# Tail of the mixture-of-experts sum: where the last two routed experts are accumulated, and the final turn back to token rows

A Trainium2 kernel in raw Bass, reviewed for correctness before it was run.

## The reference

~~~python
import numpy as np
import jax
import jax.numpy as jnp
def _softmax(x, axis=-1):
    return jax.nn.softmax(x, axis=axis)
def _gelu(x):
    return jax.nn.gelu(x, approximate=True)
def _silu(x):
    return jax.nn.silu(x)
def _sigmoid(x):
    return jax.nn.sigmoid(x)
def _layernorm(x, axis=-1, eps=1e-05):
    m = jnp.mean(x, axis=axis, keepdims=True)
    v = jnp.var(x, axis=axis, keepdims=True)
    return (x - m) / jnp.sqrt(v + eps)
def _scatter_add(tgt, idx, src, axis=0):
    return tgt.at[idx].add(src)
def _segment_sum(src, seg, n):
    return jax.ops.segment_sum(src, seg, n)
kernel_name = 'mk_decoder_preln_d1_seqx_r8_90b70a'
def setup_inputs(seed: int=0):
    np.random.seed(seed)
    _w = jnp.asarray
    def _rec_inputs():
        import jax
        import jax.numpy as jnp
        _rk = jax.random.key(seed)
        x = -0.0003929 + 0.9999 * jax.random.normal(jax.random.fold_in(_rk, 1), (8, 56, 128), jnp.float32)
        _lenS = 56 - jax.random.randint(jax.random.fold_in(_rk, 7), (8,), 0, max(1, 56 // 4) + 1, jnp.int32)
        _lenS2 = 1500 - jax.random.randint(jax.random.fold_in(_rk, 8), (8,), 0, max(1, 1500 // 4) + 1, jnp.int32)
        _ctx_1024P = jax.random.normal(jax.random.fold_in(_rk, 11), (8, 16, 128), jnp.float32)
        _ctx_1024c = jax.random.dirichlet(jax.random.fold_in(_rk, 511), 0.3 * jnp.ones((16,), jnp.float32), (8, 1500))
        _ctx_1024t = jnp.einsum('bsk,bkd->bsd', _ctx_1024c, _ctx_1024P)
        _ctx_1024t = _ctx_1024t * jax.lax.rsqrt(jnp.mean(jnp.square(_ctx_1024t)) + 1e-12) * 0.953939
        ctx_1024 = 2.81802e-05 + 1.00001 * (_ctx_1024t + 0.3 * jax.random.normal(jax.random.fold_in(_rk, 611), (8, 1500, 128), jnp.float32))
        return (x, ctx_1024)
    x, ctx_1024 = _rec_inputs()
    def _L0_attn_setup():
        import jax, jax.numpy as jnp
        import numpy as np
        N_EMBD = 128
        N_HEAD = 16
        HEAD_DIM = N_EMBD // N_HEAD
        KV_RANK = 32
        Q_RANK = 64
        ROPE_DIM = 32
        B, T = (2, 256)
        EPS = 1e-06
        def _rope_tables(T, dim):
            inv_freq = 1.0 / 10000.0 ** (np.arange(0, dim, 2, dtype=np.float32) / dim)
            t = np.arange(T, dtype=np.float32)
            freqs = np.outer(t, inv_freq)
            emb = np.concatenate([freqs, freqs], -1)
            return (jnp.asarray(np.cos(emb)), jnp.asarray(np.sin(emb)))
        def _apply_rope(x, cos, sin):
            d2 = x.shape[-1] // 2
            x1, x2 = (x[..., :d2], x[..., d2:])
            rot = jnp.concatenate([-x2, x1], axis=-1)
            return x * cos[None, None, :, :] + rot * sin[None, None, :, :]
        key = jax.random.key(seed)
        ks = jax.random.split(key, 10)
        def w(k, fan_in, fan_out):
            return jax.random.normal(k, (fan_in, fan_out), dtype=jnp.float32) * fan_in ** (-0.5)
        return {'x': jax.random.normal(ks[0], (B, T, N_EMBD), dtype=jnp.float32), 'W_kv': w(ks[1], N_EMBD, KV_RANK), 'g_kv': jnp.ones((KV_RANK,), dtype=jnp.float32), 'W_kdec': w(ks[2], KV_RANK, N_HEAD * HEAD_DIM), 'W_vdec': w(ks[3], KV_RANK, N_HEAD * HEAD_DIM), 'W_q': w(ks[4], N_EMBD, Q_RANK), 'W_qdec': w(ks[5], Q_RANK, N_HEAD * HEAD_DIM), 'W_krope': w(ks[6], N_EMBD, N_HEAD * ROPE_DIM), 'W_qrope': w(ks[7], Q_RANK, N_HEAD * ROPE_DIM), 'W_o': w(ks[8], N_HEAD * HEAD_DIM, N_EMBD)}
    _L0_attn_all = _L0_attn_setup()
    _L0_attn_in = {k: v for k, v in _L0_attn_all.items() if k in ('W_kv', 'g_kv', 'W_kdec', 'W_vdec', 'W_q', 'W_qdec', 'W_krope', 'W_qrope', 'W_o')}
    del _L0_attn_all
    def _L0_xattn_setup():
        import jax, jax.numpy as jnp
        import numpy as np
        import math
        B, L, D = (4, 512, 128)
        M = 32
        EPS = 1e-06
        key = jax.random.key(seed)
        kq, kk, kv, kp = jax.random.split(key, 4)
        Q = jax.random.normal(kq, (B, L, D), dtype=jnp.float32)
        K = jax.random.normal(kk, (B, L, D), dtype=jnp.float32)
        V = jax.random.normal(kv, (B, L, D), dtype=jnp.float32)
        projection = jax.random.normal(kp, (M, D), dtype=jnp.float32)
        return {'Q': Q, 'K': K, 'V': V, 'projection': projection}
    _L0_xattn_all = _L0_xattn_setup()
    _L0_xattn_in = {k: v for k, v in _L0_xattn_all.items() if k in ('projection',)}
    del _L0_xattn_all
    def _L0_ffn_setup():
        import jax, jax.numpy as jnp
        import numpy as np
        B, T, D, H, E, TOPK = (2, 256, 128, 512, 8, 2)
        def sq_relu(x):
            return jnp.square(jax.nn.relu(x))
        key = jax.random.key(seed)
        ks = jax.random.split(key, 6)
        s = 0.02
        return {'x': jax.random.normal(ks[0], (B, T, D), dtype=jnp.float32), 'W_router': jax.random.normal(ks[1], (D, E), dtype=jnp.float32) * s, 'W_up': jax.random.normal(ks[2], (E, D, H), dtype=jnp.float32) * s, 'W_down': jax.random.normal(ks[3], (E, H, D), dtype=jnp.float32) * s, 'W_sh_up': jax.random.normal(ks[4], (D, H), dtype=jnp.float32) * s, 'W_sh_down': jax.random.normal(ks[5], (H, D), dtype=jnp.float32) * s}
    _L0_ffn_all = _L0_ffn_setup()
    _L0_ffn_in = {k: v for k, v in _L0_ffn_all.items() if k in ('W_router', 'W_up', 'W_down', 'W_sh_up', 'W_sh_down')}
    del _L0_ffn_all
    return {'x': x, 'ctx_1024': ctx_1024, 'L0_attn_W_kv': _L0_attn_in['W_kv'], 'L0_attn_g_kv': _L0_attn_in['g_kv'], 'L0_attn_W_kdec': _L0_attn_in['W_kdec'], 'L0_attn_W_vdec': _L0_attn_in['W_vdec'], 'L0_attn_W_q': _L0_attn_in['W_q'], 'L0_attn_W_qdec': _L0_attn_in['W_qdec'], 'L0_attn_W_krope': _L0_attn_in['W_krope'], 'L0_attn_W_qrope': _L0_attn_in['W_qrope'], 'L0_attn_W_o': _L0_attn_in['W_o'], 'L0_xattn_projection': _L0_xattn_in['projection'], 'L0_ffn_W_router': _L0_ffn_in['W_router'], 'L0_ffn_W_up': _L0_ffn_in['W_up'], 'L0_ffn_W_down': _L0_ffn_in['W_down'], 'L0_ffn_W_sh_up': _L0_ffn_in['W_sh_up'], 'L0_ffn_W_sh_down': _L0_ffn_in['W_sh_down']}
def reference(x, ctx_1024, L0_attn_W_kv, L0_attn_g_kv, L0_attn_W_kdec, L0_attn_W_vdec, L0_attn_W_q, L0_attn_W_qdec, L0_attn_W_krope, L0_attn_W_qrope, L0_attn_W_o, L0_xattn_projection, L0_ffn_W_router, L0_ffn_W_up, L0_ffn_W_down, L0_ffn_W_sh_up, L0_ffn_W_sh_down):
    import jax
    import jax.numpy as jnp
    def _L0_attn_ref(x, W_kv, g_kv, W_kdec, W_vdec, W_q, W_qdec, W_krope, W_qrope, W_o):
        import jax, jax.numpy as jnp
        import numpy as np
        N_EMBD = 128
        N_HEAD = 16
        HEAD_DIM = N_EMBD // N_HEAD
        KV_RANK = 32
        Q_RANK = 64
        ROPE_DIM = 32
        B, T = (2, 256)
        EPS = 1e-06
        def _rope_tables(T, dim):
            inv_freq = 1.0 / 10000.0 ** (np.arange(0, dim, 2, dtype=np.float32) / dim)
            t = np.arange(T, dtype=np.float32)
            freqs = np.outer(t, inv_freq)
            emb = np.concatenate([freqs, freqs], -1)
            return (jnp.asarray(np.cos(emb)), jnp.asarray(np.sin(emb)))
        def _apply_rope(x, cos, sin):
            d2 = x.shape[-1] // 2
            x1, x2 = (x[..., :d2], x[..., d2:])
            rot = jnp.concatenate([-x2, x1], axis=-1)
            return x * cos[None, None, :, :] + rot * sin[None, None, :, :]
        Bx, Tx, C = x.shape
        kv_c = x @ W_kv
        kv_c = kv_c * jax.lax.rsqrt(jnp.mean(kv_c * kv_c, axis=-1, keepdims=True) + EPS) * g_kv
        q_c = x @ W_q
        def heads(y, d):
            return y.reshape(Bx, Tx, N_HEAD, d).transpose(0, 2, 1, 3)
        k_content = heads(kv_c @ W_kdec, HEAD_DIM)
        v = heads(kv_c @ W_vdec, HEAD_DIM)
        q_content = heads(q_c @ W_qdec, HEAD_DIM)
        k_rope = heads(x @ W_krope, ROPE_DIM)
        q_rope = heads(q_c @ W_qrope, ROPE_DIM)
        cos, sin = _rope_tables(Tx, ROPE_DIM)
        q_rope = _apply_rope(q_rope, cos, sin)
        k_rope = _apply_rope(k_rope, cos, sin)
        q = jnp.concatenate([q_content, q_rope], axis=-1)
        k = jnp.concatenate([k_content, k_rope], axis=-1)
        scale = 1.0 / jnp.sqrt(jnp.float32(q.shape[-1]))
        scores = jnp.einsum('bhqd,bhkd->bhqk', q, k) * scale
        causal = jnp.tril(jnp.ones((Tx, Tx), dtype=bool))
        scores = jnp.where(causal[None, None], scores, jnp.float32(-jnp.inf))
        attn = jax.nn.softmax(scores, axis=-1)
        out = jnp.einsum('bhqk,bhkd->bhqd', attn, v)
        out = out.transpose(0, 2, 1, 3).reshape(Bx, Tx, N_HEAD * HEAD_DIM)
        return out @ W_o
    def _L0_xattn_ref(Q, K, V, projection):
        import jax, jax.numpy as jnp
        import numpy as np
        import math
        B, L, D = (4, 512, 128)
        M = 32
        EPS = 1e-06
        d_model = Q.shape[-1]
        m = projection.shape[0]
        inv_sqrt_d = 1.0 / math.sqrt(d_model)
        rf_q = jnp.exp(jnp.einsum('bld,md->blm', Q * inv_sqrt_d, projection)) / math.sqrt(m)
        rf_k = jnp.exp(jnp.einsum('bld,md->blm', K * inv_sqrt_d, projection))
        KV = jnp.einsum('blm,bld->bmd', rf_k, V)
        Z = jnp.sum(rf_k, axis=1)
        out = jnp.einsum('blm,bmd->bld', rf_q, KV)
        normalizer = jnp.einsum('blm,bm->bl', rf_q, Z) + EPS
        return out / normalizer[..., None]
    def _L0_ffn_ref(x, W_router, W_up, W_down, W_sh_up, W_sh_down):
        import jax, jax.numpy as jnp
        import numpy as np
        B, T, D, H, E, TOPK = (2, 256, 128, 512, 8, 2)
        def sq_relu(x):
            return jnp.square(jax.nn.relu(x))
        Bb, Tt, Dd = x.shape
        x_flat = x.reshape(-1, Dd)
        N = x_flat.shape[0]
        logits = x_flat @ W_router
        probs = jax.nn.sigmoid(logits)
        topk_probs, topk_idx = jax.lax.top_k(probs, TOPK)
        topk_probs = topk_probs / (jnp.sum(topk_probs, axis=-1, keepdims=True) + 1e-06)
        combine = jnp.zeros((N, E), dtype=x.dtype).at[jnp.arange(N)[:, None], topk_idx].add(topk_probs)
        out = sq_relu(x_flat @ W_sh_up) @ W_sh_down
        for e in range(E):
            h = sq_relu(x_flat @ W_up[e])
            out = out + combine[:, e:e + 1] * (h @ W_down[e])
        return out.reshape(Bb, Tt, Dd)
    x = x + _L0_attn_ref(_layernorm(x, axis=-1), L0_attn_W_kv, L0_attn_g_kv, L0_attn_W_kdec, L0_attn_W_vdec, L0_attn_W_q, L0_attn_W_qdec, L0_attn_W_krope, L0_attn_W_qrope, L0_attn_W_o)
    x = x + _L0_xattn_ref(_layernorm(x, axis=-1), ctx_1024, ctx_1024, L0_xattn_projection)
    x = x + _L0_ffn_ref(_layernorm(x, axis=-1), L0_ffn_W_router, L0_ffn_W_up, L0_ffn_W_down, L0_ffn_W_sh_up, L0_ffn_W_sh_down)
    return x
_drawn_inputs = setup_inputs
def setup_inputs(seed=0):
    import zlib
    import numpy as np
    out = dict(_drawn_inputs(seed))
    spreads = {'L0_attn_g_kv': (1.0, 0.2)}
    factors = {'L0_ffn_W_router': 3.853,
     'L0_ffn_W_up': 3.716,
     'L0_ffn_W_down': 3.391,
     'L0_ffn_W_sh_up': 3.259,
     'L0_ffn_W_sh_down': 2.92}
    for name, (base, spread) in spreads.items():
        noise = np.random.default_rng([zlib.crc32(name.encode()), seed]).standard_normal(out[name].shape)
        drawn = base * np.exp(spread * noise) if base else spread * noise
        out[name] = jnp.asarray(drawn.astype(out[name].dtype))
    for name, factor in factors.items():
        out[name] = (out[name] * factor).astype(out[name].dtype)
    return out
~~~

## The kernel before

This version passed the check below.

Parts that the change does not touch are left out, as marked.

~~~python
from contextlib import ExitStack
import concourse.bass as bass
from concourse import mybir
import numpy as np
F32 = mybir.dt.float32
F32R = mybir.dt.float32r
U32 = mybir.dt.uint32
ALU = mybir.AluOpType
ACT = mybir.ActivationFunctionType
AX_X = mybir.AxisListType.X
B, T, D = 8, 56, 128
H, HD, RD = 16, 8, 32
KVR, QR = 32, 64
L, M = 1500, 32
E, HID = 8, 512
LN_EPS, RMS_EPS, XN_EPS, TOPK_EPS = 1e-5, 1e-6, 1e-6, 1e-6
SLOT = 64
PAIRS = B // 2
QK = HD + RD
HP = H // 2
VW = HD + 1
NT = B * T
GR = 4
CT = -(-L // 128)
GL = CT * 32
CW = D + 2
RING = 2
CHUNKS = HID // 128
NCH = (E + 1) * CHUNKS
PIECE = 6
NPC = NCH // PIECE
PPP = 2 * NPC // PAIRS
AHEAD = 3
DONE = (B - 2) * T
LATE = 3
LATE_AT = (3, 11, 19)
WARM = 3
WARM_KV, WARM_KT = 4, 2
WARM_RFQ, WARM_Y3 = 2, 2
NEG = -3.0e38
W128 = dict(xpad=PAIRS * 128, ident=128, wkv=KVR, wq=QR, proj=M, krope=H * RD, wo=D, router=E, mask=T, cos=RD, sin=RD, iota=E)
COL = {}
for _k, _n in W128.items():
    COL[_k] = (sum(v for v in list(W128.values())[:len(COL)]), _n)
N_X = W128["xpad"]
N_A = N_X + sum(W128[k] for k in ("ident", "wkv", "wq", "proj"))
N_W = sum(W128.values())
def decoder_layer(nc, pack128, wqcat, pack32, ctx_nat, ctx_tr, w_up, w_down, share, out):
    with ExitStack() as stack:
        def sb(name, shape, dt=F32):
            return stack.enter_context(nc.sbuf_tensor(name, shape, dt))
        def sem(name):
            return stack.enter_context(nc.semaphore(name))
# ... lines 54 to 60 left out
        wraw = sb("wraw", [128, 2, PIECE, 128])
        wuh, wul = sb("wuh", [128, NCH, 128], F32R), sb("wul", [128, NCH, 128], F32R)
        wdh, wdl = sb("wdh", [128, NCH, 128], F32R), sb("wdl", [128, NCH, 128], F32R)
        stats = sb("stats", [128, 3, PAIRS, 6])
        mv = sb("mv", [128, 3, PAIRS, 2])
# ... lines 66 to 72 left out
        kvms = sb("kvms", [128, PAIRS])
        kvrs = sb("kvrs", [128, PAIRS])
        kvnT = sb("kvnT", [KVR, PAIRS, 128])
        vv = sb("vv", [128, B, HP, 2 * VW])
        rt = [sb(f"rt{i}", [128, H, RD]) for i in range(2)]
        qtok = sb("qtok", [128, H, SLOT])
        ktok = sb("ktok", [128, H, SLOT])
        qT = sb("qT", [128, HP, 128])
        kT = sb("kT", [128, HP, 128])
        sm = sb("sm", [128, 2, HP, T])
        mx = sb("mx", [128, 2, HP])
        pr = sb("pr", [128, HP, 2, SLOT])
        pT = sb("pT", [128, HP, 128])
        rs = sb("rs", [128, H])
        at = sb("at", [128, H, HD])
        atT = sb("atT", [128, 128])
        x1 = sb("x1", [128, PAIRS, 128])
        y2 = sb("y2", [128, 128])
        y2T = sb("y2T", [128, 128])
        rfq = sb("rfq", [M, 128])
        rf = sb("rf", [128, GL])
        rft = sb("rft", [128, CT, M])
        rfs = sb("rfs", [128, CT, 2, M], F32R)
        kvlh = sb("kvlh", [2 * M, 2 * CW])
        kvs = sb("kvs", [M, B, D + 1])
        den = sb("den", [128, 2])
        x2 = sb("x2", [128, PAIRS, 128])
        y3 = sb("y3", [128, 128])
        y3T = sb("y3T", [128, PAIRS, 128])
        y3h, y3l = sb("y3h", [128, PAIRS, 128], F32R), sb("y3l", [128, PAIRS, 128], F32R)
        gate = sb("gate", [128, 3, PAIRS, E])
        top = sb("top", [128, PAIRS, 8])
        topi = sb("topi", [128, PAIRS, 8], U32)
        topf = sb("topf", [128, PAIRS, 2])
        tden = sb("tden", [128, 3, PAIRS])
        sel = sb("sel", [128, 5, PAIRS, E])
        RA = stack.enter_context(nc.psum_tensor("RA", [128, 2, 512], F32))
        RB = stack.enter_context(nc.psum_tensor("RB", [128, 2, 512], F32))
        M0 = stack.enter_context(nc.psum_tensor("M0", [128, 512], F32))
        X0 = stack.enter_context(nc.psum_tensor("X0", [128, 512], F32))
        C0 = stack.enter_context(nc.psum_tensor("C0", [128, 512], F32))
        K0 = stack.enter_context(nc.psum_tensor("K0", [128, 512], F32))
        cb = craw[:, 0:E * NT].rearrange("p (e t) -> p e t", e=E)
        hf = craw[:, E * NT:(E + 4) * NT].rearrange("p (k t) -> p k t", k=4)
        hh, hl = (ctxs[:, k * 4 * NT:(k + 1) * 4 * NT].rearrange("p (k t) -> p k t", k=4) for k in range(2))
        rl = [a[:, :, :].rearrange("p h d -> p (h d)")[:, 0:NT] for a in rt]
        ot = qT[:, :, :].rearrange("p j t -> p (j t)")[:, 0:2 * NT].rearrange("p (k t) -> p k t", k=2)
        cT = kT[0:E, 0:4, :]
        acc = kT[:, 4:8, :].rearrange("p q (i t) -> p (q i) t", i=2)
        accv = acc[:, :, 0:T]
        ends = [pr[:, 4 * k:4 * k + 4, :, :].rearrange("p j o t -> p (j o) t") for k in range(2)]
        fin = y1
        kvt, kvsq, kvn = (x1[:, k, :].rearrange("p (q d) -> p q d", q=PAIRS) for k in range(3))
        kvl, kvh = kvlh[0:M, :], kvlh[M:2 * M, :]
        ctxn = craw[:, RING * GR * GL:].rearrange("p (r d) -> p r d", r=RING)
        ctxtv = craw[:, 0:RING * GR * GL].rearrange("p (r g t) -> p r g t", r=RING, g=GR)
        ctxsv = ctxs[:, :].rearrange("p (r j k d) -> p r j k d", r=2, j=CT, k=2)
        ubank = [RA[:, 0, :], RA[:, 1, :], RB[:, 0, :], RB[:, 1, :], M0[:, :]]
        UB = len(ubank)
        obank = [C0[:, :], K0[:, :]]
        fbank = [a[:, 0:256].rearrange("p (q d) -> p q d", q=2) for a in (X0, M0)]
        def on_pool(c):
            return c % 8 in (1, 3, 7) and c < NCH - 2
        def nth(c):
            return c + AHEAD
        def piece(n):
            return n if n < AHEAD else n - AHEAD
        def span(n):
            return slice(0, DONE) if n < AHEAD else slice(DONE, NT) if piece(n) < AHEAD else slice(0, NT)
        def low_count(n):
            return sum(on_pool(piece(k)) == on_pool(piece(n)) for k in range(n + 1))
        def wait_low(engine, n):
            engine.wait_ge(S["hlp"] if on_pool(piece(n)) else S["hlv"], low_count(n))
        def tiles(b):
            return ctxn[:, b % RING, :].rearrange("p (j d) -> p j d", j=CT)
        def col(name):
            a, n = COL[name]
            return pk[:, a:a + n]
        ident = col("ident")
        xin = col("xpad").rearrange("p (q d) -> p q d", q=PAIRS)
        s_x, s_inA, s_inB, s_out = sem("s_x"), sem("s_inA"), sem("s_inB"), sem("s_out")
        s_share = sem("s_share")
        s_cb = [sem("s_cb0"), sem("s_cb1")]
        s_cn = [sem(f"s_cn{i}") for i in range(RING)]
        s_ct = [sem(f"s_ct{i}") for i in range(RING)]
        s_w = [sem("s_w0"), sem("s_w1")]
        names = """pads ln_stat ln_mean ln_eps ln_pow y1 yT qc kvtok kvcp kvsq kvss kvms kvpow kvn kvtp kvnT v vv
            pq pk rq rk qadd kadd qtp ktp qT kT sc idm smx sub prb ptp pT pv rsum atn atp atT wo x1 y2 y2tp y2T
            rfqp rfq xo den drec x2 y3 y3tp y3T y3l cs rf rft fh rfs ch cl ck kvl kvh kvs wh wl lg en one prbs topv topx topf dsum drc selc cmb
            cmtp cT up rl h hh hlv hlp dn ot acc0 accp ftp fin""".split()
        S = {n: sem("s_" + n) for n in names}
        block = stack.enter_context(nc.Block())
        @block.sync
        def _(sp):
            sp.dma_start(pk[:, 0:N_X], pack128[:, 0:N_X]).then_inc(s_x, 16)
            sp.dma_start(pk[:, N_X:N_A], pack128[:, N_X:N_A]).then_inc(s_inA, 16)
            def context_t(b):
                if b >= RING:
                    sp.wait_ge(S["cs"], b - RING + 1)
                sp.dma_start(ctxtv[:, b % RING, :, :], ctx_tr[b]).then_inc(s_ct[b % RING], 16)
            def context_n(b):
# ... lines 174 to 198 left out
            for e in range(E):
                sp.dma_start(cb[:, e, :], share[e:e + 1, :, :].rearrange("e b t -> e (b t)").broadcast_to([128, NT])).then_inc(s_cb[e > 1], 16)
            weights(k)
            for k in range(2):
# ... lines 203 to 206 left out
        def _(pe):
# ... lines 208 to 314 left out
            for p in range(PAIRS):
# ... lines 316 to 334 left out
                for o in range(2):
                    r = slice(64 * o, 64 * o + SLOT)
                    for j in range(HP):
                        if o == 0 and j % (HP // 2) == 0:
                            pe.wait_ge(S["kT"], 2 * p + 1 + j // (HP // 2))
                        for i in range(2):
# ... lines 341 to 359 left out
                for j in range(HP):
                    mm = pe.transpose(RB[:, j // 4, (j % 4) * 128:(j % 4 + 1) * 128],
                                      pr[:, j, :, :].rearrange("p o t -> p (o t)"), ident)
                    if j % (HP // 2) == HP // 2 - 1:
                        mm.then_inc(S["ptp"], 1)
# ... lines 365 to 385 left out
            attn_out(PAIRS - 1)
            def product_high(bank, wh, wl, xh, first):
                pe.matmul(bank, wh, xh, start=first, stop=False)
                pe.matmul(bank, wl, xh, start=False, stop=False)
            def product_low(bank, wh, xl, last):
                return pe.matmul(bank, wh, xl, start=False, stop=last)
            def tokens(a, b0, b1):
                return a.rearrange("p q (i t) -> p (q i) t", i=2)[:, b0:b1, 0:T]
# ... lines 394 to 399 left out
            def up(c):
                if c >= UB:
                    pe.wait_ge(S["h"], nth(c - UB) + 1)
                up_high(c, 0, B)
                up_low(c, 0, B).then_inc(S["up"], 1)
            def router(p):
                return pe.matmul(M0[:, p * E:(p + 1) * E], y3T[:, p, :], col("router"), start=True, stop=True)
            def down(n):
                c, t = piece(n), span(n)
                e, j = divmod(c, CHUNKS)
                if j == 0 and e >= 2:
                    pe.wait_ge(S["acc0"], 1) if e == 2 else pe.wait_ge(S["ot"], e - 2)
                if c % PIECE == 0:
                    pe.wait_ge(S["wl"], NPC + c // PIECE + 1)
                pe.wait_ge(S["hh"], n + 1)
                bank = obank[e % 2][:, t]
                last = j == CHUNKS - 1
                product_high(bank, wdh[:, c, :], wdl[:, c, :], hh[:, c % 4, t], j == 0 and n != nth(0))
                wait_low(pe, n)
                mm = product_low(bank, wdh[:, c, :], hl[:, c % 4, t], last)
                if n >= AHEAD:
                    mm.then_inc(S["dn"], 1)
            p, done = PAIRS - 1, B - 2
            for c in range(4):
                up_high(c, 0, done)
            pe.wait_ge(S["y3l"], p)
            for c in range(4):
                mm = up_low(c, 0, done)
                if c < AHEAD:
                    mm.then_inc(S["up"], 1)
            y2_transpose(p)
            for q in range(p):
                router(q)
            query_features(p)
            pe.wait_ge(S["kvs"], B)
            keep_warm(WARM_RFQ)
            cross_out(p)
            for n in range(AHEAD - 1):
                down(n)
            keep_warm(WARM_Y3)
            y3_transpose(p)
            down(AHEAD - 1)
            pe.wait_ge(S["y3T"], 2 * PAIRS)
            router(p).then_inc(S["lg"], 1)
            for c in range(4):
                up_high(c, done, B)
                if c == 0:
                    pe.wait_ge(S["y3l"], PAIRS)
                up_low(c, done, B).then_inc(S["up"], 1)
            pe.wait_ge(S["en"], 1)
            up(4)
            def back(p, src, first=False, last=False):
                return pe.matmul(fbank[p // 2][:, p % 2, :], src[:, 2 * p:2 * p + 2, :].rearrange("p b t -> p (b t)"), ident,
                                 start=first, stop=last)
            for c in range(NCH):
                if c == NCH - 1:
                    pe.wait_ge(S["h"], nth(c) + 1)
                    pe.wait_ge(S["accp"], E - 2)
                    for p in range(PAIRS):
                        back(p, acc, first=(p % 2 == 0))
                down(nth(c))
                if c + UB < NCH:
                    up(c + UB)
                if c == 3:
                    pe.wait_ge(S["cmb"], 1)
                    for p in range(PAIRS):
                        mm = pe.transpose(X0[0:E, p * 128:(p + 1) * 128], sel[:, 4, p, :], ident)
                    mm.then_inc(S["cmtp"], 1)
            pe.wait_ge(S["ot"], E - 1)
            for p in range(PAIRS):
                back(p, ends[0])
            for p in range(PAIRS):
                pe.wait_ge(S["ot"], E + p // 2)
                mm = back(p, ends[1], last=(p % 2 == 1))
                mm.then_inc(S["ftp"], 1)
        @block.scalar
        def _(act):
            def copy(dst, src, after, n, done, scale=1.0):
                act.wait_ge(S[after], n)
                act.activation(dst, src, ACT.Copy, scale=scale).then_inc(S[done], 1)
            def flat(a):
                return a.rearrange("p a b -> p (a b)")
            def ctx_exp(b):
                act.wait_ge(S["cs"], b + 1)
                if b >= 1:
                    act.wait_ge(S["rft"], b)
                act.activation(rf[:, :], C0[:, 0:GL], ACT.Exp,
                               scale=float(D) ** -0.5).then_inc(S["rf"], 1)
            def ctx_low(b):
                if b >= 1:
                    act.wait_ge(S["kvs"], b)
                copy(kvl[:, :], K0[M:2 * M, 0:2 * CW], "ck", b + 1, "kvl")
            def ctx_high(b):
                act.wait_ge(s_cn[b % RING], 16 * (b // RING + 1))
                if b >= 2:
                    act.wait_ge(S["ck"], b - 1)
                act.activation(ctxsv[:, b % 2, :, 0, :], tiles(b), ACT.Copy).then_inc(S["ch"], 1)
            def weights_high(k):
                act.wait_ge(s_w[k % 2], 16 * (k // 2 + 1))
                j = k % NPC
                act.activation((wuh if k < NPC else wdh)[:, j * PIECE:(j + 1) * PIECE, :], wraw[:, k % 2, :, :],
                               ACT.Copy).then_inc(S["wh"], 1)
            def y3_copies(p):
                copy(y3T[:, p, :], X0[:, 0:128], "y3tp", p + 1, "y3T")
                copy(y3h[:, p, :], X0[:, 0:128], "y3tp", p + 1, "y3T")
            def query_exp(p):
                act.wait_ge(S["rfqp"], p + 1)
                if p >= 1:
                    act.wait_ge(S["xo"], p)
                act.activation(rfq[:, :], X0[0:M, 128:256], ACT.Exp, scale=float(D) ** -0.5).then_inc(S["rfq"], 1)
            copy(flat(yT[:, :, :]), M0[:, :], "yT", 1, "qc")
            ctx_exp(0)
            copy(flat(qcT[:, :, :]), RA[0:QR, 0, :], "kvtok", 2, "kvnT")
            act.wait_ge(s_inB, 48)
            copy(flat(kvnT[:, :, :]), M0[0:KVR, :], "kvtp", 1, "kvnT", scale=p32[:, 256:257])
            def turned_queries(p):
                if p >= 1:
                    act.wait_ge(S["sc"], 2 * p)
                copy(flat(qT[:, :, :]), flat(RA[:, :, :]), "qtp", p + 1, "qT")
            ctx_high(0)
            def half(dst, g, after, p, done):
                copy(flat(dst[:, g * HP // 2:(g + 1) * HP // 2, :]), RB[:, g, :], after, 2 * p + g + 1, done)
            def probabilities(p, o):
                if o == 0:
# ... lines 524 to 526 left out
                act.wait_ge(S["sub"], 2 * p + o + 1)
                act.activation(pr[:, :, o, 0:T], sm[:, o, :, :], ACT.Exp, scale=float(QK) ** -0.5).then_inc(S["prb"], 1)
            turned_queries(0)
            for p in range(PAIRS):
# ... lines 531 to 585 left out
            y3_copies(p)
            relu(nth(0))
            act.wait_ge(S["lg"], 1)
            act.activation(gate[:, 0, :, :], M0[:, 0:PAIRS * E].rearrange("p (q e) -> p q e", q=PAIRS), ACT.Exp,
                           scale=-1.0).then_inc(S["en"], 1)
            for c in range(1, NCH):
                relu(nth(c))
                hidden_high(nth(c - 1))
                if c in LATE_AT:
                    weights_high(2 * NPC - LATE + LATE_AT.index(c))
                if c == 6:
                    copy(flat(cT[:, :, :]), X0[0:E, :], "cmtp", 1, "cT")
            hidden_high(nth(NCH - 1))
        @block.gpsimd
        def _(pool):
# ... lines 601 to 603 left out
            pool.memset(ktok[:, :, QK:SLOT], 0.0)
            pool.memset(pr[:, :, :, T:SLOT], 0.0).then_inc(S["pads"], 1)
            def power(dst, src, after, n, done):
                pool.wait_ge(S[after], n)
                pool.tensor_tensor(dst, src, mhalf[:, 0:src.shape[1]], ALU.pow).then_inc(S[done], 1)
            pool.wait_ge(S["pads"], 2)
            power(rstd[:, 0, :], vpe[:, 0, :], "ln_eps", 1, "ln_pow")
            power(kvrs[:, :], kvms[:, :], "kvms", 1, "kvpow")
            def low(dst, src, high, done):
                pool.tensor_tensor(dst, src, high.bitcast(F32), ALU.subtract).then_inc(S[done], 1)
            def ctx_lows(b):
                pool.wait_ge(S["ch"], b + 1)
                low(ctxsv[:, b % 2, :, 1, :], tiles(b), ctxsv[:, b % 2, :, 0, :], "cl")
            def weights_low(k):
                pool.wait_ge(S["wh"], k + 1)
                h, l = (wuh, wul) if k < NPC else (wdh, wdl)
                j = k % NPC
                low(l[:, j * PIECE:(j + 1) * PIECE, :], wraw[:, k % 2, :, :], h[:, j * PIECE:(j + 1) * PIECE, :], "wl")
            def ln_power(k, p):
                power(rstd[:, k, p:p + 1], vpe[:, k, p:p + 1], "ln_eps", 2 * p + k + 1, "ln_pow")
            ctx_lows(0)
            for p in range(PAIRS):
                if p >= 1:
                    ln_power(1, p - 1)
                ctx_lows(2 * p + 1)
                if p < PAIRS - 1:
                    weights_low(PPP * p)
                    weights_low(PPP * p + 1)
                if p >= 1:
                    ln_power(2, p - 1)
                if p < PAIRS - 1:
                    ctx_lows(2 * p + 2)
                    weights_low(PPP * p + 2)
            def hidden_low(n):
                c, t = piece(n), span(n)
                if not on_pool(c):
                    return
                pool.wait_ge(S["hh"], n + 1)
                if c >= 4:
                    pool.wait_ge(S["dn"], c - 3)
                low(hl[:, c % 4, t], hf[:, c % 4, t], hh[:, c % 4, t], "hlp")
            ln_power(1, PAIRS - 1)
            for n in range(AHEAD):
                hidden_low(n)
            ln_power(2, PAIRS - 1)
            def add_expert(e):
                pool.wait_ge(S["ot"], e)
                if e == 1:
                    pool.wait_ge(S["acc0"], 1)
                else:
                    pool.wait_ge(S["accp"], e - 1)
                pool.tensor_tensor(accv, accv, ot[:, e % 2, :].rearrange("p (b t) -> p b t", b=B),
                                   ALU.add).then_inc(S["accp"], 1)
            for c in range(NCH):
                hidden_low(nth(c))
                if c % CHUNKS == CHUNKS - 1 and 3 * CHUNKS - 1 <= c < NCH - 1:
                    add_expert(c // CHUNKS - 1)
                if c in LATE_AT:
                    weights_low(2 * NPC - LATE + LATE_AT.index(c))
        @block.vector
        def _(v):
            count = {}
            def step(ins, name):
                ins.then_inc(S[name], 1)
                count[name] = count.get(name, 0) + 1
            def own(name):
                v.wait_ge(S[name], count[name])
            def bcast(a, shape):
                return a.unsqueeze(len(a.shape)).broadcast_to(shape)
            def high(dst, src):
                return v.tensor_copy(dst, src)
            def low(dst, src, h):
                return v.tensor_tensor(dst, src, h.bitcast(F32), ALU.subtract)
            def features_turned(b):
                v.wait_ge(S["rf"], b + 1)
                if b >= 1:
                    own("rfs")
                step(v.transpose(rft[:, :, :].rearrange("p j m -> p (j m)"), rf[:, :]), "rft")
            def features_high(b):
                if b >= 1:
                    v.wait_ge(S["ck"], b)
                own("rft")
                step(high(rfs[:, :, 0, :], rft[:, :, :]), "fh")
            def features_low(b):
                own("fh")
                step(low(rfs[:, :, 1, :], rft[:, :, :], rfs[:, :, 0, :]), "rfs")
            def ctx_total_features(b):
                v.wait_ge(S["kvl"], b + 1)
                step(v.tensor_tensor(kvh[:, :], K0[0:M, 0:2 * CW], kvl[:, :], ALU.add), "kvh")
            def ctx_total(b):
                own("kvh")
                step(v.tensor_tensor(kvs[:, b, :], kvh[:, 0:D + 1], kvh[:, CW:CW + D + 1], ALU.add), "kvs")
            def y3_low(p):
                v.wait_ge(S["y3T"], 2 * p + 2)
                step(low(y3l[:, p, :], y3T[:, p, :], y3h[:, p, :]), "y3l")
            def ln_stats(x, k, p):
                step(v.bn_stats(stats[:, k, p, :], x), "ln_stat")
            def ln_mean(k, p):
                own("ln_stat")
                step(v.bn_aggr(mv[:, k, p, :], stats[:, k, p, :]), "ln_mean")
            def ln_eps(k, p0, p1):
                own("ln_mean")
                step(v.tensor_scalar(vpe[:, k, p0:p1], mv[:, k, p0:p1, 1], LN_EPS, None, ALU.add), "ln_eps")
            def ln_apply(dst, x, k, p):
                return v.tensor_scalar(dst, x, mv[:, k, p, 0:1], rstd[:, k, p:p + 1], ALU.subtract, ALU.mult)
            v.wait_ge(s_x, 16)
            for p in range(PAIRS):
# ... lines 711 to 721 left out
            own("kvcp")
            step(v.tensor_tensor(kvsq[:, :, :], kvt[:, :, :], kvt[:, :, :], ALU.mult), "kvsq")
            own("kvsq")
            step(v.tensor_reduce(kvss[:, :], kvsq[:, :, :], AX_X, ALU.add), "kvss")
            own("kvss")
            step(v.tensor_scalar(kvms[:, :], kvss[:, :], 1.0 / KVR, RMS_EPS, ALU.mult, ALU.add), "kvms")
            v.wait_ge(S["kvpow"], 1)
            step(v.tensor_tensor(kvn[:, :, :], kvt[:, :, :], bcast(kvrs[:, :], [128, PAIRS, KVR]), ALU.mult), "kvn")
            v.wait_ge(S["pads"], 2)
            v.memset(vv[0:64, :, :, HD:HD + 1], 1.0)
# ... lines 732 to 739 left out
            def times_cos(region):
                v.tensor_tensor(cosed, heads(region)[:, :, :, HD:QK], table("cos", 0, RD, c4), ALU.mult)
            def times_sin(region, k, done):
                a, b = (0, 16) if k == 0 else (16, 0)
                step(v.tensor_tensor(sined[:, :, :, a:a + 16], heads(region)[:, :, :, HD + b:HD + b + 16],
                                     table("sin", a, a + 16, half), ALU.mult), done)
            def content(region, tok, done):
                th = tok[:, :, :].rearrange("p (g h) d -> p g h d", g=2)
                step(v.tensor_copy(th[:, :, :, 0:HD], heads(region)[:, :, :, 0:HD]), done)
            def query_sum():
# ... lines 750 to 754 left out
            def attn_norm(p):
# ... lines 756 to 758 left out
                step(v.tensor_tensor(at[:, :, :], M0[:, 0:HP * 2 * VW].rearrange("p (h d) -> p h d", h=H)[:, :, 0:HD],
                                     bcast(rs[:, :], [128, H, HD]), ALU.mult), "atn")
            def residual1(p):
                v.wait_ge(S["wo"], p + 1)
# ... lines 763 to 777 left out
            def residual2(p):
                own("drec")
                step(v.scalar_tensor_tensor(out=x2[:, p, :], in0=X0[:, 256:256 + D], scalar=den[:, 1:2], in1=x1[:, p, :],
                                            op0=ALU.mult, op1=ALU.add), "x2")
            def stats2(p):
                own("x2")
# ... lines 784 to 797 left out
            for p in range(PAIRS):
# ... lines 799 to 837 left out
                for o in range(2):
# ... lines 839 to 842 left out
                    step(v.tensor_tensor(sm[:, o, :, :], scores, bcast(mx[:, o, :], wide), ALU.subtract), "sub")
                    if o == 0 and p >= 1:
                        norm2(p - 1)
                features_turned(2 * p + 1)
# ... lines 847 to 876 left out
            def hidden(n):
                c, t = piece(n), span(n)
                v.wait_ge(S["rl"], n + 1)
                if c >= 4:
                    v.wait_ge(S["hh"], nth(c - 4) + 1)
                    wait_low(v, nth(c - 4))
                step(v.scalar_tensor_tensor(out=hf[:, c % 4, t], in0=ubank[c % UB][:, t], scalar=0.0, in1=rl[n % 2][:, t],
                                            op0=ALU.max, op1=ALU.mult), "h")
            def hidden_low(n):
                c, t = piece(n), span(n)
                if on_pool(c):
                    return
                v.wait_ge(S["hh"], n + 1)
                if c >= 4:
                    v.wait_ge(S["dn"], c - 3)
                step(low(hl[:, c % 4, t], hf[:, c % 4, t], hh[:, c % 4, t]), "hlv")
            p = PAIRS - 1
            norm3(p - 1)
            attn_sums(p)
            attn_norm(p)
            residual1(p)
            stats1(p)
            ln_mean(1, p)
            ln_eps(1, p, p + 1)
            y3_low(p - 1)
            norm2(p)
            ctx_total_features(2 * p + 1)
            ctx_total(2 * p + 1)
            hidden(0)
            hidden(1)
            hidden_low(0)
            cross_sums(p)
            cross_recip()
            residual2(p)
            stats2(p)
            ln_mean(2, p)
            ln_eps(2, p, p + 1)
            for n in range(2, AHEAD):
                hidden(n)
            norm3(p)
            for n in range(2, AHEAD):
                hidden_low(n)
            y3_low(p)
            def tok(a):
                return a.rearrange("p (b t) -> p b t", b=B)
            def expert_out(e):
                v.wait_ge(S["dn"], CHUNKS * (e + 1))
                if e == 0:
                    step(v.tensor_copy(accv, tok(obank[0][:, 0:NT])), "acc0")
                    return
                v.wait_ge(s_cb[e > 2], 16 * (2 if e <= 2 else E - 2))
                if e == E - 1:
                    step(v.tensor_tensor(ends[0][:, :, 0:T], tok(obank[e % 2][:, 0:NT]), tok(cb[:, e - 1, :]), ALU.mult), "ot")
                    return
                if e == E:
                    for k in range(2):
                        b = slice(k * B // 2, (k + 1) * B // 2)
                        step(v.tensor_tensor(ends[1][:, b, 0:T], tok(obank[e % 2][:, 0:NT])[:, b, :], tok(cb[:, e - 1, :])[:, b, :],
                                             ALU.mult), "ot")
                    return
                if e >= 3:
                    v.wait_ge(S["accp"], e - 2)
                step(v.tensor_tensor(ot[:, e % 2, :], obank[e % 2][:, 0:NT], cb[:, e - 1, :], ALU.mult), "ot")
            shape = [128, PAIRS, E]
            def choose_probs():
                v.memset(acc[:, :, T:SLOT], 0.0)
                v.wait_ge(S["en"], 1)
                step(v.tensor_scalar(gate[:, 1, :, :], gate[:, 0, :, :], 1.0, None, ALU.add), "one")
                own("one")
                step(v.reciprocal(gate[:, 2, :, :], gate[:, 1, :, :]), "prbs")
            def choose_top():
                own("prbs")
                for p in range(PAIRS):
                    step(v.max(top[:, p, :], gate[:, 2, p, :]), "topv")
                own("topv")
                for p in range(PAIRS):
                    step(v.max_index(topi[:, p, :], top[:, p, :], gate[:, 2, p, :]), "topx")
            def choose_share():
                own("topx")
                step(v.tensor_copy(topf[:, :, :], topi[:, :, 0:2]), "topf")
                step(v.tensor_tensor(tden[:, 0, :], top[:, :, 0], top[:, :, 1], ALU.add), "dsum")
                own("dsum")
                step(v.tensor_scalar(tden[:, 1, :], tden[:, 0, :], TOPK_EPS, None, ALU.add), "dsum")
                own("dsum")
                step(v.reciprocal(tden[:, 2, :], tden[:, 1, :]), "drc")
                own("topf")
                iota = col("iota").unsqueeze(1).broadcast_to(shape)
                for k in range(2):
                    step(v.tensor_tensor(sel[:, k, :, :], iota, bcast(topf[:, :, k], shape), ALU.is_equal), "selc")
            def choose_weights():
                own("selc")
                for k in range(2):
                    step(v.tensor_tensor(sel[:, 2 + k, :, :], sel[:, k, :, :], bcast(top[:, :, k], shape), ALU.mult), "selc")
                own("selc")
                step(v.tensor_tensor(sel[:, 0, :, :], sel[:, 2, :, :], sel[:, 3, :, :], ALU.add), "selc")
                own("selc")
                own("drc")
                step(v.tensor_tensor(sel[:, 4, :, :], sel[:, 0, :, :], bcast(tden[:, 2, :], shape), ALU.mult), "cmb")
            for c in range(NCH):
                hidden(nth(c))
                if c >= 1:
                    hidden_low(nth(c - 1))
                if 1 <= c <= 4:
                    (choose_probs, choose_top, choose_share, choose_weights)[c - 1]()
                if c % CHUNKS == CHUNKS - 1 and c > CHUNKS:
                    expert_out(c // CHUNKS - 1)
            hidden_low(nth(NCH - 1))
            expert_out(E)
            for k in range(2):
                v.wait_ge(S["ftp"], 2 * k + 2)
                step(v.tensor_tensor(fin[:, 2 * k:2 * k + 2, :], fbank[k],
                                     x2[:, 2 * k:2 * k + 2, :], ALU.add), "fin")
def _constants():
    mask = np.zeros((2, SLOT, T), np.float32)
    mask[:, :T] = np.where(np.tril(np.ones((T, T), bool)), 0.0, NEG)
    inv_freq = 1.0 / 10000.0 ** (np.arange(0, RD, 2, dtype=np.float32) / RD)
    freqs = np.outer(np.arange(T, dtype=np.float32), inv_freq)
    cos, sin = np.zeros((2, SLOT, RD), np.float32), np.zeros((2, SLOT, RD), np.float32)
    cos[:, :T] = np.cos(np.concatenate([freqs, freqs], -1))
    sin[:, :T] = np.sin(np.concatenate([-freqs, freqs], -1))
    return {
        "ident": np.eye(128, dtype=np.float32), "mask": mask.reshape(128, T), "cos": cos.reshape(128, RD),
        "sin": sin.reshape(128, RD), "iota": np.tile(np.arange(E, dtype=np.float32), (128, 1)),
    }
def kernel(x, ctx_1024, L0_attn_W_kv, L0_attn_g_kv, L0_attn_W_kdec, L0_attn_W_vdec, L0_attn_W_q, L0_attn_W_qdec,
           L0_attn_W_krope, L0_attn_W_qrope, L0_attn_W_o, L0_xattn_projection, L0_ffn_W_router, L0_ffn_W_up,
           L0_ffn_W_down, L0_ffn_W_sh_up, L0_ffn_W_sh_down):
    import concourse.bacc as _bacc
    from concourse.bass_utils import run_bass_kernel_spmd as _run
    a = {k: np.asarray(v) for k, v in locals().items() if k[0] != "_"}
    xp = np.zeros((PAIRS, 2, SLOT, D), np.float32)
    xp[:, :, :T] = a["x"].reshape(PAIRS, 2, T, D)
    parts = _constants() | {
        "xpad": xp.reshape(PAIRS, 128, D).transpose(1, 0, 2).reshape(128, PAIRS * D),
        "wkv": a["L0_attn_W_kv"], "wq": a["L0_attn_W_q"], "krope": a["L0_attn_W_krope"], "wo": a["L0_attn_W_o"],
        "proj": a["L0_xattn_projection"].T, "router": a["L0_ffn_W_router"],
    }
    pack128 = np.concatenate([parts[k] for k in W128], 1)
    wqcat = np.concatenate([a["L0_attn_W_qdec"].reshape(QR, H, HD), a["L0_attn_W_qrope"].reshape(QR, H, RD)], 2)
    pack32 = np.concatenate([a["L0_attn_W_kdec"], a["L0_attn_W_vdec"], a["L0_attn_g_kv"].reshape(KVR, 1)], 1)
    c = np.zeros((B, GR * GL, CW), np.float32)
    c[:, :L, :D] = a["ctx_1024"]
    c[:, :L, D:] = 1.0
    ctx_nat = c.reshape(B, GR, CT, 32, CW).transpose(0, 1, 3, 2, 4).reshape(B, 128, CT * CW)
    ctx_tr = c[:, :, :D].transpose(0, 2, 1).reshape(B, D, GR, GL)
    up = np.concatenate([a["L0_ffn_W_sh_up"][None], a["L0_ffn_W_up"]], 0).reshape(E + 1, D, CHUNKS, 128)
    down = np.concatenate([a["L0_ffn_W_sh_down"][None], a["L0_ffn_W_down"]], 0).reshape(NCH, 128, D)
    arrays = {
        "pack128": pack128, "wqcat": wqcat.reshape(QR, H * QK), "pack32": pack32, "ctx_nat": ctx_nat, "ctx_tr": ctx_tr,
        "w_up": up.transpose(1, 0, 2, 3).reshape(D, NCH, 128), "w_down": down.transpose(1, 0, 2),
    }
    arrays = {k: np.ascontiguousarray(v) for k, v in arrays.items()}
    nc = _bacc.Bacc("TRN2", target_bir_lowering=False, num_devices=1)
    args = [nc.dram_tensor(k, v.shape, mybir.dt.from_np(v.dtype), kind="ExternalInput").ap() for k, v in arrays.items()]
    out = nc.dram_tensor("out", (128, PAIRS, D), F32, kind="ExternalOutput").ap()
    share = nc.dram_tensor("share", (E, B, T), F32, kind="Internal").ap()
    decoder_layer(nc, *args, share, out)
    got = _run(nc, [arrays], core_ids=[0]).results[0]["out"]
    return got.reshape(2, SLOT, PAIRS, D).transpose(2, 0, 1, 3)[:, :, :T].reshape(B, T, D)
~~~

## The change

The change simplifies the end of the expert sum. Expert 7 now takes the ordinary route: VectorE scales it into `ot` and GpSimd adds it to `acc`, so only expert 8 keeps a separate buffer, `end`. TensorE then turns `acc` and `end` back into token rows one pair of batch pairs at a time, with eight transposing matmuls instead of twelve and one `ftp` increment per PSUM bank. The first half of the output can thus be finished while the second is still being turned.

~~~diff
--- before.py
+++ after.py
@@ -119,9 +119,9 @@
         ot = qT[:, :, :].rearrange("p j t -> p (j t)")[:, 0:2 * NT].rearrange("p (k t) -> p k t", k=2)
         cT = kT[0:E, 0:4, :]
         acc = kT[:, 4:8, :].rearrange("p q (i t) -> p (q i) t", i=2)
         accv = acc[:, :, 0:T]
-        ends = [pr[:, 4 * k:4 * k + 4, :, :].rearrange("p j o t -> p (j o) t") for k in range(2)]
+        end = pr[:, 0:4, :, :].rearrange("p j o t -> p (j o) t")
         fin = y1
         kvt, kvsq, kvn = (x1[:, k, :].rearrange("p (q d) -> p q d", q=PAIRS) for k in range(3))
         kvl, kvh = kvlh[0:M, :], kvlh[M:2 * M, :]
         ctxn = craw[:, RING * GR * GL:].rearrange("p (r d) -> p r d", r=RING)
@@ -451,27 +451,24 @@
             def back(p, src, first=False, last=False):
                 return pe.matmul(fbank[p // 2][:, p % 2, :], src[:, 2 * p:2 * p + 2, :].rearrange("p b t -> p (b t)"), ident,
                                  start=first, stop=last)
             for c in range(NCH):
-                if c == NCH - 1:
-                    pe.wait_ge(S["h"], nth(c) + 1)
-                    pe.wait_ge(S["accp"], E - 2)
-                    for p in range(PAIRS):
-                        back(p, acc, first=(p % 2 == 0))
                 down(nth(c))
                 if c + UB < NCH:
                     up(c + UB)
                 if c == 3:
                     pe.wait_ge(S["cmb"], 1)
                     for p in range(PAIRS):
                         mm = pe.transpose(X0[0:E, p * 128:(p + 1) * 128], sel[:, 4, p, :], ident)
                     mm.then_inc(S["cmtp"], 1)
-            pe.wait_ge(S["ot"], E - 1)
-            for p in range(PAIRS):
-                back(p, ends[0])
-            for p in range(PAIRS):
-                pe.wait_ge(S["ot"], E + p // 2)
-                mm = back(p, ends[1], last=(p % 2 == 1))
+            pe.wait_ge(S["accp"], E - 1)
+            for k in range(2):
+                pair = (2 * k, 2 * k + 1)
+                for p in pair:
+                    back(p, acc, first=(p == pair[0]))
+                pe.wait_ge(S["ot"], E + k)
+                for p in pair:
+                    mm = back(p, end, last=(p == pair[1]))
                 mm.then_inc(S["ftp"], 1)
         @block.scalar
         def _(act):
             def copy(dst, src, after, n, done, scale=1.0):
@@ -655,9 +652,9 @@
                 pool.tensor_tensor(accv, accv, ot[:, e % 2, :].rearrange("p (b t) -> p b t", b=B),
                                    ALU.add).then_inc(S["accp"], 1)
             for c in range(NCH):
                 hidden_low(nth(c))
-                if c % CHUNKS == CHUNKS - 1 and 3 * CHUNKS - 1 <= c < NCH - 1:
+                if c % CHUNKS == CHUNKS - 1 and c >= 3 * CHUNKS - 1:
                     add_expert(c // CHUNKS - 1)
                 if c in LATE_AT:
                     weights_low(2 * NPC - LATE + LATE_AT.index(c))
         @block.vector
@@ -924,15 +921,12 @@
                 if e == 0:
                     step(v.tensor_copy(accv, tok(obank[0][:, 0:NT])), "acc0")
                     return
                 v.wait_ge(s_cb[e > 2], 16 * (2 if e <= 2 else E - 2))
-                if e == E - 1:
-                    step(v.tensor_tensor(ends[0][:, :, 0:T], tok(obank[e % 2][:, 0:NT]), tok(cb[:, e - 1, :]), ALU.mult), "ot")
-                    return
                 if e == E:
                     for k in range(2):
                         b = slice(k * B // 2, (k + 1) * B // 2)
-                        step(v.tensor_tensor(ends[1][:, b, 0:T], tok(obank[e % 2][:, 0:NT])[:, b, :], tok(cb[:, e - 1, :])[:, b, :],
+                        step(v.tensor_tensor(end[:, b, 0:T], tok(obank[e % 2][:, 0:NT])[:, b, :], tok(cb[:, e - 1, :])[:, b, :],
                                              ALU.mult), "ot")
                     return
                 if e >= 3:
                     v.wait_ge(S["accp"], e - 2)
@@ -982,9 +976,9 @@
                     expert_out(c // CHUNKS - 1)
             hidden_low(nth(NCH - 1))
             expert_out(E)
             for k in range(2):
-                v.wait_ge(S["ftp"], 2 * k + 2)
+                v.wait_ge(S["ftp"], k + 1)
                 step(v.tensor_tensor(fin[:, 2 * k:2 * k + 2, :], fbank[k],
                                      x2[:, 2 * k:2 * k + 2, :], ALU.add), "fin")
 def _constants():
     mask = np.zeros((2, SLOT, T), np.float32)
~~~

## The check

The check is the build for the chip, then a run in the instruction-level simulator with its race detector on. The run must end, and the outputs must be finite and agree with the reference within bounds. The ways it can end:

A. it passes
B. a data race: two accesses to the same memory (SBUF, PSUM or DRAM) that nothing orders, a PSUM bank conflict among them
C. a semaphore race: a wait that different increments can meet, or an increment or clear that is not ordered with a wait and can change what the wait sees
D. deadlock or hang: instructions wait on each other for ever, whether the build finds the cycle, the simulator stops, or the run times out
E. NaN or inf turns up in an output or on the way
F. wrong values: finite, but they differ from the reference by more than the check allows
G. a read of memory that was never written or still holds another tile's data, or an access out of bounds
H. the build refuses the kernel: no space, an operand or instruction that the hardware rules do not allow, or a check of the builder such as low-precision accumulation
I. the chip stops the program with an error

## The review, before the run

Constants: E = 8, CHUNKS = 4, NCH = 36, AHEAD = 3, UB = 5, so `nth(35)` = 38.

**Count of `accp`.** GpSimd calls `add_expert(c // CHUNKS - 1)` at c = 11, 15, …, 35, which is e = 1…7. That gives seven increments, and `pe.wait_ge(S["accp"], E - 1)` asks for 7. Each add waits for `ot >= e` and, past the first, for its own `accp >= e - 1`, so the in-place updates of `accv` are serial.

**Count of `ot`.** Experts 1 to 7 give one each and expert 8 gives two, nine in all as before. `pe.wait_ge(S["ot"], E + k)` asks for 8 and 9. The first half of `end` covers batches 0 to 3, which pairs 0 and 1 read. The second covers 4 to 7 for pairs 2 and 3. The `down` wait `ot >= e - 2` is at most 6 and keeps its meaning.

**Reuse of `ot`.** Expert 7 writes slot 1, last read by the add of expert 5. `v.wait_ge(S["accp"], e - 2)` is 5, which is that add.

**Count of `ftp`.** `mm.then_inc` now sits outside the inner loop, so there is one increment per k. VectorE waits for `k + 1`. The increment is on the last matmul of the bank, and matmuls complete in order.

**The removed wait on `h` (least trusted place).** The old code waited for `h >= 39` before writing X0 and M0. M0 is `ubank[4]`, used by chunk 34 (34 % 5 = 4), so `back` must not start before `hidden(nth(34))` has read it.
- `accp >= 7` implies the seventh `ot`. VectorE issues that in `expert_out(7)` at c = 35, after `hidden(nth(35))`, so all reads of `ubank` precede it.
- ScalarE's relu reads precede those through `v.wait_ge(S["rl"], n + 1)`.
- `down(nth(35))` also waits for `hh >= 39`, which needs the last `hf`.

The wait was therefore redundant at the new position.

**X0.** Its last reader is the `cT` copy on ScalarE at c = 6, before the later relus that the same chain covers. The share DMAs that feed `cb` lie behind it too.

**PSUM groups.** Per bank the order is start on the even pair, no start on the odd pair, then two accumulating matmuls with stop on the last. The first start clears the bank's bits, so the odd pair overwrites its own columns and then accumulates. This is the old order within each bank. While VectorE reads X0 for k = 0, TensorE writes M0, a different bank. `expert_out(8)` reads C0 and `expert_out(7)` reads K0, while `down` for expert 8 writes C0 only.

**Deadlock.** `expert_out(7)` needs `dn >= 32` and `accp >= 5`. `down` for chunks up to 31 depends on none of the new waits. At c = 31 GpSimd issues `hidden_low` before `add_expert(6)`. Chunk 33 is the last on GpSimd, since `c < NCH - 2` excludes 35, so `add_expert(7)` holds back nothing `down` needs. VectorE issues `hidden_low(nth(35))` after `expert_out(7)`, whose needs are already met by then. TensorE's wait for `accp` depends on no later TensorE work.

**Padding and uninitialised reads.** `end` is `pr[:, 0:4]`, the region `ends[0]` used. Its columns T:SLOT are zeroed by `pool.memset(pr[:, :, :, T:SLOT], 0.0)`, and the softmax writes only 0:T. The columns of `acc` past T are zeroed in `choose_probs`, before any `ot`. Shapes are [128, 8, 64] as before.

**Old readers of `pr`.** They are the attention transposes, far behind the `dn >= 36` wait of expert 8.

**Semaphore races.** `accp`, `ot` and `ftp` each have one incrementing engine.

**Shares.** Expert 7 uses `cb[:, 6, :]` behind `s_cb[1] >= 96`, six DMAs of 16, as before.

**Numerics.** Expert 7 moves from a PSUM addition to an fp32 add on GpSimd. Every expert still enters the sum exactly once.

Chances: A 0.93, B 0.025, C 0.005, D 0.01, E 0.003, F 0.015, G 0.005, H 0.005, I 0.002.

Forecast: A

## The result

The version passed the check.

## An earlier try

An earlier version of this change deadlocked:

~~~text
DeadlockException: Deadlock detected!
simulate(): machine quiescent with 6 timeline(s) still parked — deadlock:
  core 0 I-121: parked on SemWait { wait: SyncWait { sync_type: semaphore, id: 206, ant_name: Some("s_fin"), wait_mode: sem_ge_imm, wait_value: Some(2), wait_reg: None }, receive_overhead_ns: 0 }
  core 0 I-2394: parked on SemWait { wait: SyncWait { sync_type: semaphore, id: 205, ant_name: Some("s_ftp"), wait_mode: sem_ge_imm, wait_value: Some(4), wait_reg: None }, receive_overhead_ns: 7 }
  core 0 I-2399: parked on DeviceAcquire { device: Engine { engine: DVE, component: WAIT_STAGE }, role: OTHER, parts: DeviceParts { mask: 65535, mode: 0 } }
  core 0 I-2401: parked on SemWait { wait: SyncWait { sync_type: semaphore, id: 97, ant_name: Some("barrier_Pool_Activation_PE_DVE_SP_release"), wait_mode: sem_ge_imm, wait_value: Some(1), wait_reg: None }, receive_overhead_ns: 4 }
  core 0 I-2403: parked on SemWait { wait: SyncWait { sync_type: semaphore, id: 97, ant_name: Some("barrier_Pool_Activation_PE_DVE_SP_release"), wait_mode: sem_ge_imm, wait_value: Some(1), wait_reg: None }, receive_overhead_ns: 12 }
[cut]
~~~

From that version to this one:

~~~diff
--- before.py
+++ after.py
@@ -971,19 +971,19 @@
                 if c >= 1:
                     hidden_low(nth(c - 1))
                 if 1 <= c <= 4:
                     (choose_probs, choose_top, choose_share, choose_weights)[c - 1]()
                 if c % CHUNKS == CHUNKS - 1 and c > CHUNKS:
                     expert_out(c // CHUNKS - 1)
             hidden_low(nth(NCH - 1))
             expert_out(E)
             for k in range(2):
-                v.wait_ge(S["ftp"], 2 * k + 2)
+                v.wait_ge(S["ftp"], k + 1)
                 step(v.tensor_tensor(fin[:, 2 * k:2 * k + 2, :], fbank[k],
                                      x2[:, 2 * k:2 * k + 2, :], ALU.add), "fin")
 def _constants():
     mask = np.zeros((2, SLOT, T), np.float32)
     mask[:, :T] = np.where(np.tril(np.ones((T, T), bool)), 0.0, NEG)
     inv_freq = 1.0 / 10000.0 ** (np.arange(0, RD, 2, dtype=np.float32) / RD)
     freqs = np.outer(np.arange(T, dtype=np.float32), inv_freq)
     cos, sin = np.zeros((2, SLOT, RD), np.float32), np.zeros((2, SLOT, RD), np.float32)
     cos[:, :T] = np.cos(np.concatenate([freqs, freqs], -1))
~~~

## Which parts matter

Each of these was run through the same check:

- the change without its part at lines 455 to 459 (from `if c == NCH - 1:`) of the kernel before: failed with a data race ("RaceCondition: Single-core race (core 0) / WRITE(kT) without proper synchronization with prior op READ(kT) which is PE instruction #761, but this WRITE is only synchronized with PE instructions through #751. / Prior Instruction I-1153 :  PE Matmult wait:S[s_accp]>=6 out=[dt.float32@X0_set:[[512, 128], [1, 128]]] in=[dt.float32@pk_set+512:[[1544, 128], [1, 128]], dt.float32@kT_set+512:[[1024, 128], [1, 128]]] start_tensor_calc=True stop_tensor_calc=False tile_size=(128, 128) tile_position=(0, 0) ")

## Why

**Expert 7's sum and the matmuls that read it.** `acc` lives in `kT[:, 4:8]`. GpSimd now adds expert 7 to it, because the bound `c < NCH - 1` is gone. `add_expert` runs at c = 11, 15, …, 35, for e = 1 to 7, so `accp` reaches 7. TensorE reads `acc` only after `pe.wait_ge(S["accp"], E - 1)`, which is 7 and so the last add.

The part-out run decides that the early reads had to go. With `if c == NCH - 1:` and its body left in, TensorE read `acc` after `pe.wait_ge(S["accp"], E - 2)`, which is 6. The tool reports "WRITE(kT) without proper synchronization with prior op READ(kT)". It names a matmul waiting on "S[s_accp]>=6" that reads kT at element 512 and writes X0. Row width 1024 puts element 512 at `kT[:, 4, :]`, so this is `back(0, acc, …)`.

The report does not name the write. By the code it is the seventh `add_expert`, since `kT` has no other writer left at that point. That add waits for `ot >= 7` and `accp >= 6`, and neither covers a matmul issued after `accp` reached 6. In the old kernel 6 was the final count, so the same matmuls were safe. Removing the block and raising the wait to 7 belong together with the longer add loop.

**The count of `ftp`.** The increment moved out of the inner loop, so TensorE makes two in all, not four. VectorE now waits for `k + 1`, which is 1 and then 2.

The earlier try kept `2 * k + 2` and deadlocked. In code order, TensorE's tail with `mm.then_inc(S["ftp"], 1)` comes first and VectorE's final loop after it. TensorE gives its two increments and has no more to give. VectorE passes k = 0 at 2 and then waits at k = 1 for 4. The dump shows "s_ftp" with "wait_value: Some(4)". The wait on "s_fin" for 2 is a consequence: the second `fin` step stands behind VectorE's parked wait. The code of that last waiter is left out above.

**The halves of `end`.** Experts 1 to 7 raise `ot` to 7 and expert 8 raises it to 8 and 9. `pe.wait_ge(S["ot"], E + k)` asks for 8 and 9, each before the pairs that read that half. Waiting for 8 in both trips would let TensorE read the second half before it is scaled (not run).

**The add loop's bound.** With the old bound on GpSimd, `accp` would stop at 6 and TensorE's wait for 7 could not be met (not run).

**X0 and M0.** The removed `h >= 39` wait is implied by `accp >= 7`. The seventh `ot` follows `hidden(nth(35))` in VectorE's order, and that follows every other read of `ubank`. Within each bank the start is on the even pair only. The odd pair finds its bits clear and overwrites, then `end` accumulates. While VectorE reads X0 for k = 0, TensorE writes M0, another bank.

**Not settled.** No run isolates the `h` wait, the `ot` waits or the order of starts; these rest on the code. Whether the part-out version would also give wrong values is not shown, because it stopped at the race. No timing is shown.

## On a chip

Nothing shown ran on a chip, so the result there is open. The sharing of one bank by two pairs with a single start rests on the clear-then-overwrite rule that the Trainium skill measures on trn2 (page "PSUM — Partial Sum Buffer"), which also warns that a mistake there gives wrong numbers with no error.

## The review in hindsight

The forecast was right. The other runs bear on two of its counts. "That gives seven increments, and `pe.wait_ge(S["accp"], E - 1)` asks for 7" closes the place where the part-out run races. "there is one increment per k. VectorE waits for `k + 1`" closes the place where the earlier try hung.

There is one real gap. The review put its least trust in the removed `h` wait, and discussed the deleted block almost only as that wait and its effect on X0 and M0. It did not say that the block's reads of `acc` at `accp >= 6` became unsafe once GpSimd had a seventh add to make. The line `c >= 3 * CHUNKS - 1` beside the deleted `E - 2` shows this: six is no longer the last count. The verdict was unaffected, since the new wait was checked with the right number.

## What to carry to other kernels

When one more update is sent through an accumulator, find every wait that used the old final count: a reader released one update too early can race with the new write. When an increment moves out of an inner loop, recount the total and recheck every wait on it: a waiter that asks for more than the new total stays parked for ever. Check both ends of the semaphore in the same pass, because each half of such a change can look sound alone.
